# A change to a kernel

A Trainium2 kernel in Tile. Each change is traced through the code before it is run; then its result is given, and at the end why.

## The inputs

From the reference program:

~~~python
kernel_name = 'mk_conv_seq_d4_conv_nchw64_434d3b'
~~~

The reference program's inputs, by name, type and shape:

~~~text
x: float32 [2, 64, 96, 96]
L0_conv_g_w: float32 [64, 64]
L0_conv_g_b: float32 [64]
L0_conv_theta_w: float32 [64, 64]
L0_conv_theta_b: float32 [64]
L0_conv_phi_w: float32 [64, 64]
L0_conv_phi_b: float32 [64]
L0_conv_w_w: float32 [64, 64]
L0_conv_w_b: float32 [64]
L0_conv_bn_gamma: float32 [64]
L0_conv_bn_beta: float32 [64]
L0_conv_bn_mean: float32 [64]
L0_conv_bn_var: float32 [64]
L1_conv_dwh_w: float32 [64, 1, 3, 1]
L1_conv_dwh_b: float32 [64]
L1_conv_dww_w: float32 [64, 1, 1, 3]
L1_conv_dww_b: float32 [64]
L1_conv_conv_w: float32 [64, 64, 1, 1]
L1_conv_conv_b: float32 [64]
L1_conv_bn_g: float32 [64]
L1_conv_bn_b: float32 [64]
L1_conv_bn_m: float32 [64]
L1_conv_bn_v: float32 [64]
L1_conv_ln_g: float32 [64]
L1_conv_ln_b: float32 [64]
L1_conv_in_proj_w: float32 [256, 64]
L1_conv_convd_w: float32 [128, 1, 4]
L1_conv_convd_b: float32 [128]
L1_conv_x_proj_w: float32 [36, 128]
L1_conv_dt_proj_w: float32 [128, 4]
L1_conv_dt_proj_b: float32 [128]
L1_conv_A_log: float32 [128, 16]
L1_conv_Dp: float32 [128]
L1_conv_out_proj_w: float32 [64, 128]
L2_conv_norm_w: float32 [4, 64]
L2_conv_in_proj_w: float32 [4, 256, 64]
L2_conv_conv_w: float32 [4, 128, 1, 4]
L2_conv_conv_b: float32 [4, 128]
L2_conv_x_proj_w: float32 [4, 36, 128]
L2_conv_dt_proj_w: float32 [4, 128, 4]
L2_conv_dt_proj_b: float32 [4, 128]
L2_conv_A_log: float32 [4, 128, 16]
L2_conv_Dp: float32 [4, 128]
L2_conv_out_proj_w: float32 [4, 64, 128]
L2_conv_tlin_w: float32 [128, 64]
L2_conv_tlin_b: float32 [64]
L2_conv_flin_w: float32 [128, 64]
L2_conv_flin_b: float32 [64]
L3_conv_conv_w: float32 [72, 64]
~~~

## The kernel

This version passes the check below. Parts that the changes do not touch are left out, as marked.

~~~python
from contextlib import ExitStack
from types import SimpleNamespace
import numpy as np
import concourse.bass as bass
import concourse.tile as tile
from concourse import mybir
from concourse._compat import with_exitstack
from concourse.masks import make_identity
FP = mybir.dt.float32
AF = mybir.ActivationFunctionType
ALU = mybir.AluOpType
AX = mybir.AxisListType
PSUM = bass.MemoryType.PSUM
P = 128
B, C, H, W = 2, 64, 96, 96
L = H * W
EPS = 1e-5
NB = 512
D_STATE, DT_RANK, D_CONV = 16, 4, 4
HALF = 4 * W
CH = 2 * HALF
SEQS = CH // W
NMAMBA = 5
# ... lines 24 to 35 left out
def offsets(spec):
    at, n = {}, 0
    for name, width in spec:
        at[name] = (n, n + width)
# ... lines 40 to 43 left out
def rows_of(b):
    return slice(b * C, (b + 1) * C)
def setup(ctx, tc, x, cols, mats, dtw):
    nc = tc.nc
    const = ctx.enter_context(tc.tile_pool(name="const", bufs=1))
    big = ctx.enter_context(tc.tile_pool(name="big", bufs=1))
# ... lines 50 to 52 left out
    k.dtw = const.tile([DT_RANK, NMAMBA * P], FP, name="dtw")
# ... lines 54 to 56 left out
    k.xa = big.tile([P, L], FP, name="xa")
    k.xb = big.tile([P, L], FP, name="xb")
    step = L // 6
    for i in range(6):
        nc.sync.dma_start(out=k.xa[:, bass.ts(i, step)], in_=x[:, bass.ts(i, step)])
    k.ident = const.tile([P, P], FP, name="ident")
    make_identity(nc, k.ident)
    k.mean_c = const.tile([P, P], FP, name="mean_c")
# ... lines 65 to 67 left out
    k.eps = const.tile([P, 1], FP, name="eps")
# ... lines 69 to 71 left out
    k.col = lambda name, rows=slice(0, P): k.cols[rows, COL_AT[name][0] : COL_AT[name][1]]
    k.mat = lambda name, rows=slice(0, P): k.mats[rows, MAT_AT[name][0] : MAT_AT[name][1]]
    return k
def batch_norm(k, name, gamma, beta, mean, var, before):
    nc = k.nc
    sd = k.const.tile([P, 1], FP, name=f"{name}_sd")
    scale = k.const.tile([P, 1], FP, name=f"{name}_scale")
    bias = k.const.tile([P, 1], FP, name=f"{name}_bias")
    nc.scalar.activation(sd, k.col(var), AF.Sqrt, bias=k.eps)
    nc.vector.reciprocal(scale, sd)
    nc.vector.tensor_mul(scale, scale, k.col(gamma))
    nc.vector.tensor_sub(bias, k.col(before), k.col(mean))
    nc.vector.scalar_tensor_tensor(bias, bias, scale, k.col(beta), ALU.mult, ALU.add)
    return scale, bias
def layer0(k, x):
    nc, tc = k.nc, k.tc
    scale, bias = batch_norm(k, "bn0", "bn0_gamma", "bn0_beta", "bn0_mean", "bn0_var", "w_b")
    bad = layer0_direct(k, scale, bias)
    with tc.If(nc.values_load(bad, min_val=0, max_val=1) > 0):
        nc.sync.dma_start(out=k.xa, in_=x)
        layer0_general(k, scale, bias)
def layer0_direct(k, scale, bias):
    nc, tc = k.nc, k.tc
    KEYS = L // P
    FW = 3 * NB
    NBLK = L // NB
    low, high = 1e-26, 1e30
    with (
        tc.tile_pool(name="att", bufs=1) as att,
        tc.tile_pool(name="att_e", bufs=6) as ep,
        tc.tile_pool(name="att_w", bufs=2) as wp,
        tc.tile_pool(name="att_f", bufs=2, space=PSUM) as pf,
        tc.tile_pool(name="att_y", bufs=1, space=PSUM) as py,
        tc.tile_pool(name="att_m", bufs=1, space=PSUM) as pm,
    ):
# ... lines 107 to 112 left out
        for b in range(B):
# ... lines 114 to 117 left out
            for i in range(NBLK):
                blk = bass.ts(i, NB)
                p = pf.tile([P, FW], FP, tag="f", name="proj")
                x4 = k.xa[rows, blk].rearrange("p (m n) -> p m n", m=4)
                nc.tensor.matmul(p[:, :NB], lhsT=theta_w[rows].rearrange("p a c -> p (a c)"), rhs=k.xa[rows, blk], start=True, stop=True)
                for j in range(2):
                    nc.tensor.matmul(
                        p[rows_of(j), NB : NB + 2 * P].rearrange("p (m n) -> p m n", m=2),
                        lhsT=k.mat("phi_w", rows),
# ... lines 127 to 130 left out
                for j in range(4):
                    nc.tensor.matmul(
                        p[:, 2 * NB + j * C : 2 * NB + (j + 1) * C],
                        lhsT=k.xa[rows, bass.ts(4 * i + j, P)],
                        rhs=k.mat("g_w", rows),
# ... lines 136 to 138 left out
                nc.scalar.activation(theta[:, blk], p[:, :NB], AF.Identity, bias=k.col("theta_b"))
                nc.vector.tensor_scalar(phi[:, bass.ts(i, 2 * P)], p[:, NB : NB + 2 * P], k.col("phi_b"), None, ALU.add)
                nc.vector.tensor_add(
                    g[:, 4 * i : 4 * i + 4],
                    p[:, 2 * NB : 2 * NB + 4 * C].rearrange("p (j c) -> p j c", j=4),
                    k.mat("g_b").unsqueeze(1).to_broadcast([P, 4, C]),
                )
            def scores(i, pair):
                fs = [pf.tile([P, FW], FP, tag="f", name="f_exp") for _ in range(2)]
                for j in range(6):
                    m = 6 * pair + j
                    at = rows_of(m % 2)
                    nc.tensor.matmul(
                        fs[j // 3][:, bass.ts(j % 3, NB)],
                        lhsT=phi[at, bass.ts(m // 2, P)],
                        rhs=theta[at, bass.ts(i, NB)],
                        start=True,
                        stop=True,
                    )
                es = []
                for f in fs:
                    e = ep.tile([P, FW], FP, tag="e", name="e")
                    nc.scalar.activation(e, f, AF.Exp)
                    es.append(e)
                return es
            def values(y, pair, es):
                for j in range(6):
                    m = 6 * pair + j
                    nc.tensor.matmul(
                        y[rows_of(m % 2)],
                        lhsT=g[:, m, :],
                        rhs=es[j // 3][:, bass.ts(j % 3, NB)],
                        start=m < 2,
                        stop=m >= KEYS - 2,
                    )
            def project(i, acc, ys):
# ... lines 175 to 188 stand in the diff
            NPAIR = KEYS // 6
            steps = [(i, pair) for i in range(NBLK) for pair in range(NPAIR)]
            blocks = {}
            def finish(i, pair, es):
                if pair == 0:
# ... lines 194 to 200 stand in the diff
                if pair == 0:
                    blocks[i] = SimpleNamespace(acc=wp.tile([P, FW], FP, tag="acc", name="acc_e"))
                acc = blocks[i].acc
                es = scores(i, pair)
                if last is not None:
                    finish(*last)
                if pair == 0:
                    nc.vector.tensor_add(acc, es[0], es[1])
                else:
                    for e in es:
                        nc.vector.tensor_add(acc, acc, e)
                last = i, pair, es
                if pair == 1 and i:
                    project(i - 1, blocks[i - 1].acc, blocks[i - 1].ys)
            finish(*last)
            project(NBLK - 1, acc, blocks[NBLK - 1].ys)
        worst = att.tile([P, 1], FP, name="worst")
        nc.vector.tensor_reduce(worst, ok, AX.X, ALU.min)
        bad = k.const.tile([P, 1], mybir.dt.int32, name="bad")
        nc.vector.tensor_scalar(bad, worst, 0.5, None, ALU.is_lt)
        return bad[:1]
def layer0_general(k, scale, bias):
    nc, tc = k.nc, k.tc
    KR = 96
    KEYS = L // P
    FW = 3 * NB
    NBLK = L // NB
    with (
        tc.tile_pool(name="att", bufs=1) as att,
        tc.tile_pool(name="att_e", bufs=3) as ep,
        tc.tile_pool(name="att_w", bufs=2) as wp,
        tc.tile_pool(name="att_f", bufs=2, space=PSUM) as pf,
        tc.tile_pool(name="att_y", bufs=1, space=PSUM) as py,
        tc.tile_pool(name="att_m", bufs=1, space=PSUM) as pm,
    ):
# ... lines 236 to 238 left out
        for b in range(B):
            rows = rows_of(b)
            theta = att.tile([KR, L], FP, tag="theta", name=f"theta{b}")
            phi = att.tile([KR, L], FP, tag="phi", name=f"phi{b}")
            g = k.xb.rearrange("p (m c) -> p m c", m=KEYS)
# ... lines 244 to 247 left out
            for i in range(NBLK):
                blk = bass.ts(i, NB)
                p = pf.tile([P, FW], FP, tag="f", name="proj")
                nc.tensor.matmul(p[:C, :NB], lhsT=k.mat("theta_w", rows), rhs=k.xa[rows, blk], start=True, stop=True)
                nc.tensor.matmul(p[:C, NB : 2 * NB], lhsT=k.mat("phi_w", rows), rhs=k.xa[rows, blk], start=True, stop=True)
                for j in range(4):
                    nc.tensor.matmul(
                        p[:, 2 * NB + j * C : 2 * NB + (j + 1) * C],
                        lhsT=k.xa[rows, bass.ts(4 * i + j, P)],
# ... lines 257 to 267 left out
            def maxima(i):
                pt = pm.tile([P, NB], FP, tag="m", name="maxrow")
                for st in range(4):
                    mx = wp.tile([P, L // FW], FP, tag="mx", name="mx")
                    for mt in range(L // FW):
                        f = pf.tile([P, FW], FP, tag="f", name="f_max")
                        for j in range(3):
                            nc.tensor.matmul(
                                f[:, bass.ts(j, NB)],
                                lhsT=theta[:, bass.ts(4 * i + st, P)],
                                rhs=phi[:, bass.ts(3 * mt + j, NB)],
# ... lines 279 to 281 left out
                        nc.vector.reduce_max(mx[:, mt : mt + 1], f, axis=AX.X)
                    nc.vector.tensor_reduce(negmax[st][:, C : C + 1], mx, AX.X, ALU.max, negate=True)
                    nc.tensor.matmul(pt[: C + 1, bass.ts(st, P)], lhsT=negmax[st], rhs=k.ident, start=True, stop=True)
                nc.vector.tensor_copy(theta[C : C + 1, bass.ts(i, NB)], pt[C : C + 1])
            def attend(i):
                y = py.tile([P, NB], FP, tag="y", name="y_att")
                def values(mt, e):
                    for j in range(3):
                        m = 3 * mt + j
                        nc.tensor.matmul(y, lhsT=g[:, m, :], rhs=e[:, bass.ts(j, NB)], start=m == 0, stop=m == KEYS - 1)
                last = None
                for mt in range(KEYS // 3):
                    f = pf.tile([P, FW], FP, tag="f", name="f_exp")
                    for j in range(3):
                        nc.tensor.matmul(
                            f[:, bass.ts(j, NB)],
                            lhsT=phi[:, bass.ts(3 * mt + j, P)],
                            rhs=theta[:, bass.ts(i, NB)],
                            start=True,
                            stop=True,
                        )
                    e = ep.tile([P, FW], FP, tag="e", name="e")
                    nc.scalar.activation(e, f, AF.Exp)
                    if last is not None:
                        values(*last)
                    last = mt, e
                values(*last)
                inv = wp.tile([C, NB], FP, tag="inv", name="inv")
                nc.vector.reciprocal(inv, y[C:])
                yn = wp.tile([C, NB], FP, tag="yn", name="yn")
                nc.vector.tensor_mul(yn, y[:C], inv)
                return yn
            def project(i, yn):
                po = pm.tile([P, NB], FP, tag="m", name="po_att")
                nc.tensor.matmul(po[rows], lhsT=k.mat("w_w", slice(0, C)), rhs=yn, start=True, stop=True)
                t = wp.tile([P, NB], FP, tag="t", name="t_att")
                nc.scalar.activation(t[rows], po[rows], AF.Identity, bias=bias[rows], scale=scale[rows])
                out = k.xa[rows, bass.ts(i, NB)]
                nc.gpsimd.tensor_add(out, out, t[rows])
            maxima(0)
            yn = None
            for i in range(NBLK):
                if i + 1 < NBLK:
                    maxima(i + 1)
                if yn is not None:
# ... lines 327 to 339 stand in the diff
    t = SimpleNamespace()
    t.member = pool.tile([P, 8], FP, name="member")
    nc.vector.reduce_sum(t.member, k.ident.rearrange("p (g i) -> p i g", i=8), axis=AX.X)
    t.group = pool.tile([P, 2, G], FP, name="group")
    for j in range(2):
        nc.vector.reduce_sum(t.group[:, j], k.ident.rearrange("p (g i) -> p g i", i=8), axis=AX.X)
    t.turned = pool.tile([P, G, G], FP, name="turned")
# ... lines 347 to 410 stand in the diff
        self.k, self.nc, self.t = k, k.nc, tables
        self.wk, self.dram, self.ps_b, self.ps_x, self.ps_y, self.ps_m = wk, dram, ps_b, ps_x, ps_y, ps_m
    def work(self, tag, n=CH, **kw):
        return self.wk.tile([P, n], FP, tag=tag, name=tag, **kw)
    @staticmethod
# ... lines 416 to 479 stand in the diff
        nc.gpsimd.tensor_add(dt, dt, log)
        yield
        yield
        nc.gpsimd.tensor_mul(e, dt, u.xc)
        if not u.carry:
            first = W - 1 if u.rev else 0
            nc.gpsimd.memset(dt.rearrange("p (n t) -> p n t", t=W)[:, :, first : first + 1], 1e30)
        yield
        yield
        u.rows = self.dram.tile([2 * P, 2 * CH], FP, tag="rows", name="rows")
        for j in range(2):
            nc.sync.dma_start(out=u.rows[j * P : (j + 1) * P], in_=both)
    def read(self, u, step):
        u.dtu[step] = self.work("spread", 2 * CH, bufs=6)
        self.nc.sync.dma_start(out=u.dtu[step], in_=u.rows[8 * step : 8 * step + P])
    def decay(self, u, step):
        da = u.dtu[step][:, :CH]
        self.nc.scalar.activation(da, da, AF.Exp, scale=u.w.rates[:, step : step + 1])
    def shared(self, u):
        sides, u.B = self.two(self.ps_b, "b", "B")
        for j, p in enumerate(sides):
            self.nc.tensor.matmul(p, lhsT=u.w.bc[0], rhs=u.xc[:, bass.ts(j, HALF)], start=True, stop=True)
    def scan(self, u, step):
        nc = self.nc
        da, x = u.dtu[step][:, :CH], u.dtu[step][:, CH:]
        _, bx = self.two(self.ps_x, "x", "bx")
        nc.vector.tensor_mul(bx, x, u.B)
        h = u.h[step] = self.work("h", bufs=8)
        way = slice(None, None, -1) if u.rev else slice(None)
        first = u.carry[:, step : step + 1] if u.carry else 0.0
        nc.vector.tensor_tensor_scan(h[:, way], da[:, way], bx[:, way], first, ALU.mult, ALU.add)
        if u.carry:
            nc.gpsimd.tensor_copy(first, h[:, CH - 1 :])
        nc.gpsimd.tensor_mul(h, h, u.C)
# ... lines 514 to 576 stand in the diff
        tc.tile_pool(name="ssm_x", bufs=1, space=PSUM),
# ... lines 578 to 724 stand in the diff
    ):
        pad = wp.tile([P, HP, WP], FP, name="pad")
        nc.scalar.copy(pad[:, 1 : H + 1, 1 : W + 1], img)
        nc.gpsimd.tensor_copy(pad[:, 0:1, 1 : W + 1], img[:, 1:2, :])
        nc.gpsimd.tensor_copy(pad[:, HP - 1 :, 1 : W + 1], img[:, H - 2 : H - 1, :])
# ... lines 730 to 736 stand in the diff
        nc.tensor.matmul(pf, lhsT=gap, rhs=k.mat("filt_w"), start=True, stop=True)
        filt = wp.tile([P, TAPS, G], FP, name="filt")
        nc.scalar.activation(filt, pf.rearrange("p (g t) -> p t g", g=G), AF.Tanh)
        nc.vector.tensor_mul(filt, filt, k.mat("group").unsqueeze(1).to_broadcast([P, TAPS, G]))
        taps = wp.tile([P, TAPS], FP, name="taps")
        nc.vector.reduce_sum(taps, filt, axis=AX.X)
        n = H // 4
        for r in range(0, H, n):
            a = acc[:, r : r + n, :]
            for t in range(TAPS):
                i, j = divmod(t, 3)
                nc.vector.scalar_tensor_tensor(
                    a,
                    pad[:, r + i : r + i + n, j : j + W],
                    taps[:, t : t + 1],
                    img[:, r : r + n, :] if t == 0 else a,
# ... lines 753 to 765 stand in the diff
    return np.concatenate([v, v], axis=0)
MAMBA_ARGS = ("in_proj_w", "conv_w", "conv_b", "x_proj_w", "dt_proj_w", "dt_proj_b", "A_log", "Dp", "out_proj_w")
def laid_out(a):
    vec = {
        n: twice(a[f"L0_conv_{m}"])
        for n, m in (
            ("theta_b", "theta_b"),
            ("phi_b", "phi_b"),
            ("w_b", "w_b"),
            ("bn0_gamma", "bn_gamma"),
            ("bn0_beta", "bn_beta"),
            ("bn0_mean", "bn_mean"),
            ("bn0_var", "bn_var"),
        )
    }
    for n, m in (("bn1_g", "bn_g"), ("bn1_b", "bn_b"), ("bn1_m", "bn_m"), ("bn1_v", "bn_v")):
        vec[n] = twice(a[f"L1_conv_{m}"])
    for n in ("dwh_w", "dww_w", "dwh_b", "dww_b", "conv_b", "ln_g", "ln_b"):
        vec[n] = twice(a[f"L1_conv_{n}"])
    for n in ("tlin_b", "flin_b"):
        vec[n] = twice(a[f"L2_conv_{n}"])
    mat = {n: twice(a[f"L0_conv_{n}"].T) for n in ("theta_w", "phi_w", "g_w", "w_w")}
    mat["g_b"] = np.broadcast_to(a["L0_conv_g_b"], (P, C))
    mat["tlin_w"], mat["flin_w"] = a["L2_conv_tlin_w"], a["L2_conv_flin_w"]
    mat["conv_w"] = np.zeros((P, P), np.float32)
    for b in range(B):
        mat["conv_w"][rows_of(b), rows_of(b)] = a["L1_conv_conv_w"].reshape(C, C).T
    mat["filt_w"] = twice(a["L3_conv_conv_w"].T)
    mat["group"] = np.equal(np.arange(P)[:, None] % C // 8, np.arange(8)).astype(np.float32)
    dtw = []
    for i in range(NMAMBA):
        if i:
            p = {n: a[f"L2_conv_{n}"][i - 1] for n in MAMBA_ARGS}
            vec[f"norm_w{i}"] = twice(a["L2_conv_norm_w"][i - 1])
        else:
            p = {n: a[f"L1_conv_{'convd' + n[4:] if n.startswith('conv') else n}"] for n in MAMBA_ARGS}
        vec[f"convd_w{i}"] = p["conv_w"].reshape(P, D_CONV)
        for n, m in (("convd_b", "conv_b"), ("dt_b", "dt_proj_b"), ("Dp", "Dp")):
            vec[f"{n}{i}"] = p[m].reshape(P, 1)
        vec[f"A_log{i}"] = p["A_log"]
        mat[f"in_w{i}"] = twice(p["in_proj_w"].T)
        mat[f"x_w{i}"] = p["x_proj_w"].T
        mat[f"out_w{i}"] = p["out_proj_w"].T
        dtw.append(p["dt_proj_w"].T)
    return {
        "x": np.ascontiguousarray(a["x"].reshape(P, L)),
        "cols": np.concatenate([vec[n] for n, _ in COLS], axis=1),
        "mats": np.concatenate([mat[n] for n, _ in MATS], axis=1),
        "dtw": np.concatenate(dtw, axis=1),
    }
def kernel(**inputs):
    import concourse.bacc as bacc
    from concourse.bass_utils import run_bass_kernel_spmd
    arrays = laid_out({n: np.asarray(v) for n, v in inputs.items()})
# ... lines 820 to 829 left out
~~~

## The check

Each version is built for the chip and then run in the instruction-level simulator with its race detector on. The run must end, and the outputs must be finite and agree with the reference within bounds. A version can fail by a data race, a semaphore race, a deadlock, NaN or inf, wrong values, a read of memory that it has not written, or a refusal by the build. The simulator fills memory that was never written with NaN and refuses most reads of bytes that still belong to an earlier tile. Tile gives a tile its slot at its first write; tiles of one tag take their slots in the order in which the code first writes them, while other ready work may be reordered; a deadlock over slots is found when the kernel is built.

## Change 1, to the kernel above

~~~diff
--- before.py
+++ after.py
@@ -175,14 +175,14 @@
                 po = pm.tile([P, NB], FP, tag="m", name="sums")
                 for j in range(3):
                     nc.tensor.matmul(po, lhsT=ones, rhs=acc[:, bass.ts(j, NB)], start=j == 0, stop=j == 2)
-                inv = wp.tile([P, NB], FP, tag="inv", name="inv")
+                inv = wp.tile([P, NB], FP, tag="inv", bufs=1, name="inv")
                 nc.vector.scalar_tensor_tensor(ok, po, high, ok, ALU.is_le, ALU.mult)
                 nc.vector.scalar_tensor_tensor(ok, po, low, ok, ALU.is_ge, ALU.mult)
                 nc.vector.reciprocal(inv, po)
                 nc.vector.tensor_mul(inv, inv, ys)
                 po = pm.tile([P, NB], FP, tag="m", name="po_att")
                 nc.tensor.matmul(po[rows], lhsT=k.mat("w_w"), rhs=inv, start=True, stop=True)
-                t = wp.tile([P, NB], FP, tag="t", name="t_att")
+                t = wp.tile([P, NB], FP, tag="t", bufs=1, name="t_att")
                 nc.scalar.activation(t[rows], po[rows], AF.Identity, bias=bias[rows], scale=scale[rows])
                 out = k.xa[rows, bass.ts(i, NB)]
                 nc.gpsimd.tensor_add(out, out, t[rows])
@@ -194,7 +194,7 @@
                     blocks[i].y = py.tile([P, NB], FP, tag="y", name="y_att")
                 values(blocks[i].y, pair, es)
                 if pair == NPAIR - 1:
-                    blocks[i].ys = wp.tile([P, NB], FP, tag="ys", name="ys")
+                    blocks[i].ys = wp.tile([P, NB], FP, tag="ys", bufs=1, name="ys")
                     nc.vector.tensor_copy(blocks[i].ys, blocks[i].y)
             last = None
             for i, pair in steps:
@@ -327,13 +327,18 @@
                     project(i - 1, yn)
                 yn = attend(i)
             project(NBLK - 1, yn)
-def inverse_root(k, wp, mean_square):
-    n = mean_square.shape[1]
-    sd = wp.tile([P, n], FP, tag="sd", name="sd")
-    k.nc.scalar.activation(sd, mean_square, AF.Sqrt, bias=k.eps)
-    inv = wp.tile([P, n], FP, tag="inv", name="inv_sd")
-    k.nc.vector.reciprocal(inv, sd)
-    return inv
+class Carver:
+    def __init__(self, whole):
+        self.whole, self.at = whole, 0
+    def tile(self, shape, dtype, name=None):
+        n = int(np.prod(shape[1:]))
+        t = self.whole[: shape[0], self.at : self.at + n]
+        self.at += n
+        if len(shape) == 3:
+            t = t.rearrange("p (a b) -> p a b", b=shape[2])
+        if len(shape) == 4:
+            t = t.rearrange("p (a b c) -> p a b c", b=shape[2], c=shape[3])
+        return t
 def mamba_tables(k, pool):
     nc = k.nc
     G = P // 8
@@ -347,64 +352,68 @@
     two = t.group.rearrange("p j g -> p (j g)")
     for n in range(G):
         nc.vector.tensor_copy(t.turned[:, n], two[:, G - n : 2 * G - n])
-    twice = pool.tile([P, 2, P], FP, name="twice")
-    nc.vector.tensor_copy(twice, k.ident.unsqueeze(1).to_broadcast([P, 2, P]))
-    twice = twice.rearrange("p j c -> p (j c)")
-    t.gather = [twice[:, P - 8 * n : 2 * P - 8 * n] for n in range(G)]
+    pair = pool.tile([P, 2, P], FP, name="pair")
+    nc.vector.tensor_copy(pair, k.ident.unsqueeze(1).to_broadcast([P, 2, P]))
+    pair = pair.rearrange("p j c -> p (j c)")
+    t.gather = [pair[:, P - 8 * n : 2 * P - 8 * n] for n in range(G)]
+    t.centre = pool.tile([P, P], FP, name="centre")
+    nc.vector.tensor_sub(t.centre, k.ident, k.mean_c)
+    t.placed = pool.tile([P, D_STATE, 8], FP, name="placed")
+    t.rates = pool.tile([P, G, G], FP, name="turned_rates")
     return t
-def mamba_weights(k, pool, ps, tables, i):
+def mamba_weights(k, w, pool, product, tables, i):
     nc = k.nc
-    def product(lhsT, rhs, m, n):
-        p = ps.tile([P, 2 * NB], FP, tag="m", name="mm")
-        nc.tensor.matmul(p[:m, :n], lhsT=lhsT, rhs=rhs, start=True, stop=True)
-        return p[:m, :n]
+    G = P // 8
     a = pool.tile([P, D_STATE], FP, name=f"A{i}")
     nc.scalar.activation(a, k.col(f"A_log{i}"), AF.Exp)
     nc.vector.tensor_scalar_mul(a, a, -1.0)
-    placed = pool.tile([P, D_STATE, 8], FP, tag="placed", name="placed")
     nc.vector.tensor_mul(
-        placed,
+        tables.placed,
         tables.member.unsqueeze(1).to_broadcast([P, D_STATE, 8]),
         a.unsqueeze(2).to_broadcast([P, D_STATE, 8]),
     )
-    G = P // 8
-    all_rates = product(placed.rearrange("p s i -> p (s i)"), tables.group[:, 0], P, G)
-    turned = pool.tile([P, G, G], FP, tag="turned_rates", name="turned_rates")
-    nc.vector.tensor_mul(turned, tables.turned, all_rates.unsqueeze(1).to_broadcast([P, G, G]))
-    rates = pool.tile([P, G], FP, name=f"rates{i}")
-    nc.vector.reduce_sum(rates, turned, axis=AX.X)
+    p = product(tables.placed.rearrange("p s i -> p (s i)"), tables.group[:, 0], P, G)
+    yield
+    nc.vector.tensor_mul(tables.rates, tables.turned, p.unsqueeze(1).to_broadcast([P, G, G]))
+    w.rates = pool.tile([P, G], FP, name=f"rates{i}")
+    nc.vector.reduce_sum(w.rates, tables.rates, axis=AX.X)
     in_w = k.mat(f"in_w{i}")
     if i:
         nc.vector.tensor_scalar_mul(in_w, in_w, k.col(f"norm_w{i}"))
+    yield
     conv_w = k.col(f"convd_w{i}")
-    taps = pool.tile([P, D_CONV, P], FP, name=f"taps{i}")
+    w.taps = pool.tile([P, D_CONV, P], FP, name=f"taps{i}")
     for j in range(D_CONV):
-        row = product(conv_w[:, j : j + 1].to_broadcast([P, P]), k.ident, P, P)
-        nc.vector.tensor_mul(taps[:, j], in_w[:, :P], row)
+        p = product(conv_w[:, j : j + 1].to_broadcast([P, P]), k.ident, P, P)
+        yield
+        nc.vector.tensor_mul(w.taps[:, j], in_w[:, :P], p)
+        yield
     x_w = k.mat(f"x_w{i}")
     low = pool.tile([DT_RANK, P], FP, name=f"low{i}")
-    nc.vector.tensor_copy(low, product(x_w[:, :DT_RANK], k.ident, DT_RANK, P))
-    step = pool.tile([P, P], FP, name=f"step{i}")
-    nc.vector.tensor_copy(step, product(low, k.dtw[:, bass.ts(i, P)], P, P))
+    p = product(x_w[:, :DT_RANK], k.ident, DT_RANK, P)
+    yield
+    nc.vector.tensor_copy(low, p)
+    yield
+    p = product(low, k.dtw[:, bass.ts(i, P)], P, P)
+    yield
+    w.step = pool.tile([P, P], FP, name=f"step{i}")
+    nc.vector.tensor_copy(w.step, p)
+    w.direct = pool.tile([P, P], FP, name=f"direct{i}")
+    nc.vector.tensor_scalar_mul(w.direct, k.ident, k.col(f"Dp{i}"))
     bc = pool.tile([P, 2, D_STATE, 8], FP, name=f"bc{i}")
     for j in range(2):
         at = DT_RANK + j * D_STATE
         nc.vector.tensor_copy(bc[:, j], x_w[:, at : at + D_STATE].unsqueeze(2).to_broadcast([P, D_STATE, 8]))
-    return SimpleNamespace(
-        rates=rates,
-        taps=taps,
-        gate_w=in_w[:, P:],
-        step=step,
-        bc=[bc[:, j].rearrange("p s i -> p (s i)") for j in range(2)],
-        conv_b=k.col(f"convd_b{i}"),
-        dt_b=k.col(f"dt_b{i}"),
-        Dp=k.col(f"Dp{i}"),
-        out_w=k.mat(f"out_w{i}"),
-    )
+    w.gate_w = in_w[:, P:]
+    w.bc = [bc[:, j].rearrange("p s i -> p (s i)") for j in range(2)]
+    w.conv_b, w.dt_b = k.col(f"convd_b{i}"), k.col(f"dt_b{i}")
+    w.out_w = k.mat(f"out_w{i}")
+    yield
 class Mamba:
     STEPS = P // 8
-    HEAD = 8
-    TAIL = 5
+    HEAD = 4
+    OUTPUT = 2
+    TAIL = 13
     READ = 4
     DECAY = 2
     def __init__(self, k, tables, wk, dram, ps_b, ps_x, ps_y, ps_m):
@@ -416,64 +425,116 @@
     def two(pool, tag, name):
         p = pool.tile([P, 2 * NB], FP, tag=tag, name=name)
         return [p[:, NB - HALF : NB], p[:, NB : NB + HALF]], p[:, NB - HALF : NB + HALF]
-    def mm(self, lhsT, rhs, rows=slice(0, P)):
+    def product(self, lhsT, rhs, m, n):
+        p = self.ps_m.tile([P, 2 * NB], FP, tag="m", name="mm")[:m, :n]
+        self.nc.tensor.matmul(p, lhsT=lhsT, rhs=rhs, start=True, stop=True)
+        return p
+    def mm(self, terms, rows=slice(0, P)):
         sides, whole = self.two(self.ps_m, "m", "mm")
         for j, p in enumerate(sides):
-            self.nc.tensor.matmul(p[rows], lhsT=lhsT, rhs=rhs[:, bass.ts(j, HALF)], start=True, stop=True)
-        return whole
+            for n, (lhsT, rhs) in enumerate(terms):
+                x = rhs(j)
+                o = p[rows]
+                if len(x.shape) == 3:
+                    o = o.rearrange("p (n t) -> p n t", n=x.shape[1])
+                self.nc.tensor.matmul(o, lhsT=lhsT, rhs=x, start=n == 0, stop=n == len(terms) - 1)
+        return whole[rows]
+    @staticmethod
+    def halves(t):
+        return lambda j: t[:, bass.ts(j, HALF)]
     def convolved(self, u):
         rows = rows_of(u.b)
+        x = u.norm.x[rows]
         sides, whole = self.two(self.ps_m, "m", "conv")
-        xb = self.k.xb[rows]
         for half, p in enumerate(sides):
-            c0 = u.c0 + half * HALF
+            c0 = D_CONV - 1 + half * HALF
             for j in range(D_CONV):
                 lhsT = u.w.taps[rows, D_CONV - 1 - j]
                 flags = dict(start=j == 0, stop=j == D_CONV - 1)
                 if u.carry:
-                    lost = j if c0 == 0 else 0
-                    self.nc.tensor.matmul(p[:, lost:], lhsT=lhsT, rhs=xb[:, c0 + lost - j : c0 + HALF - j], **flags)
+                    self.nc.tensor.matmul(p, lhsT=lhsT, rhs=x[:, c0 - j : c0 + HALF - j], **flags)
                     continue
                 p3 = p.rearrange("p (n t) -> p n t", t=W)
-                x3 = xb[:, c0 : c0 + HALF].rearrange("p (n t) -> p n t", t=W)
+                x3 = x[:, c0 : c0 + HALF].rearrange("p (n t) -> p n t", t=W)
                 late, early = slice(j, W), slice(0, W - j)
                 o, i = (early, late) if u.rev else (late, early)
                 self.nc.tensor.matmul(p3[:, :, o], lhsT=lhsT, rhs=x3[:, :, i], **flags)
         return whole
+    def normed(self, u):
+        nc, n = self.nc, u.norm
+        rows = rows_of(u.b)
+        if n.done:
+            for _ in range(4):
+                yield
+            return
+        n.done = True
+        n.x = self.work("xn", D_CONV - 1 + CH)
+        sq = self.work("sq", bufs=1)[rows]
+        x = n.x[rows, D_CONV - 1 :]
+        mean = self.k.mean_c[rows, rows]
+        if u.carry:
+            p = self.mm([(self.t.centre[rows, rows], self.halves(u.image))], rows)
+            yield
+            nc.scalar.activation(sq, p, AF.Square)
+            nc.scalar.copy(x, p)
+            p = self.mm([(mean, self.halves(sq))], rows)
+        else:
+            yield
+            seq = u.image.shape
+            nc.scalar.activation(sq.rearrange("p (n t) -> p n t", n=seq[1]), u.image, AF.Square)
+            p = self.mm([(mean, self.halves(sq))], rows)
+        yield
+        nc.scalar.activation(sq, p, AF.Ln, bias=self.k.eps[rows])
+        nc.scalar.activation(sq, sq, AF.Exp, scale=-0.5)
+        if u.carry:
+            before = n.x[rows, : D_CONV - 1]
+            if n.before is None:
+                nc.gpsimd.memset(before, 0.0)
+            else:
+                nc.gpsimd.tensor_copy(before, n.before.x[rows, CH:])
+            nc.gpsimd.tensor_mul(x, x, sq)
+        else:
+            split = lambda t: t.rearrange("p (n t) -> p n t", n=seq[1])
+            nc.gpsimd.tensor_mul(split(x), u.image, split(sq))
+        yield
+        if u.carry:
+            nc.scalar.activation(x, x, AF.Identity, bias=self.k.col("ln_b", rows), scale=self.k.col("ln_g", rows))
+        yield
     def head(self, u):
         nc, w = self.nc, u.w
         rows = rows_of(u.b)
+        yield from self.normed(u)
         raw = self.work("raw", 2 * CH, bufs=3)
         u.xc, u.gate = raw[:, :CH], raw[:, CH:]
         p = self.convolved(u)
         yield
         nc.scalar.activation(u.xc, p, AF.Identity, bias=w.conv_b)
-        p = self.mm(w.gate_w[rows], self.k.xb[rows, u.c0 : u.c0 + CH])
+        p = self.mm([(w.gate_w[rows], self.halves(u.norm.x[rows, D_CONV - 1 :]))])
         yield
         nc.scalar.copy(u.gate, p)
         nc.scalar.activation(raw, raw, AF.Silu)
         nc.scalar.preload_act_table_set("natural_log_exp_and_others")
         yield
         yield
-        v = self.mm(w.step, u.xc)
+        v = self.mm([(w.step, self.halves(u.xc))])
         yield
         both = self.work("dtu", 2 * CH, bufs=1)
         dt, e = both[:, :CH], both[:, CH:]
         log, kept = self.work("log", bufs=1), self.work("kept", bufs=1)
         nc.scalar.activation(e, v, AF.Abs, bias=w.dt_b)
         nc.scalar.activation(dt, v, AF.Relu, bias=w.dt_b)
-        p = self.mm(w.bc[1], u.xc)
         yield
         nc.scalar.activation(e, e, AF.Exp, scale=-1.0)
         nc.scalar.activation(kept, e, AF.Identity, bias=1.0)
         nc.scalar.activation(kept, kept, AF.Identity, bias=self.k.minus)
         yield
         nc.scalar.activation(log, e, AF.Ln, bias=1.0)
+        nc.gpsimd.tensor_sub(kept, e, kept)
+        yield
+        p = self.mm([(w.bc[1], self.halves(u.xc))])
+        yield
         u.C = self.work("C")
         nc.scalar.copy(u.C, p)
-        nc.gpsimd.tensor_sub(kept, e, kept)
-        yield
-        yield
         nc.gpsimd.tensor_add(log, log, kept)
         yield
         yield
@@ -514,63 +575,99 @@
     def gather(self, u, step):
         if step == 0:
             u.y_sides, u.y_all = self.two(self.ps_y, "y", "y_ssm")
+            for j, p in enumerate(u.y_sides):
+                self.nc.tensor.matmul(p, lhsT=u.w.direct, rhs=u.xc[:, bass.ts(j, HALF)], start=True, stop=False)
         for j, p in enumerate(u.y_sides):
             self.nc.tensor.matmul(
                 p,
                 lhsT=self.t.gather[step],
                 rhs=u.h[step][:, bass.ts(j, HALF)],
-                start=step == 0,
+                start=False,
                 stop=step == self.STEPS - 1,
             )
     def output(self, u):
-        y = u.y = self.work("yg", bufs=3)
-        self.nc.vector.scalar_tensor_tensor(y, u.xc, u.w.Dp, u.y_all, ALU.mult, ALU.add)
+        y = u.y = self.work("yg")
+        self.nc.scalar.copy(y, u.y_all)
         self.nc.gpsimd.tensor_mul(y, y, u.gate)
-    def run(self, units):
+    def tail(self, u):
+        if not u.last:
+            return
+        rows = rows_of(u.b)
+        p = self.mm([(lhsT, rhs(one)) for one in u.last for lhsT, rhs in one.out], rows)
+        yield
+        if u.lin_b is None:
+            self.nc.scalar.copy(u.image, p)
+        else:
+            p = p.rearrange("p (n t) -> p n t", n=SEQS)
+            self.nc.scalar.activation(u.image, p, AF.Identity, bias=u.lin_b)
+    def run(self, units, first, other):
         for u in units:
             u.dtu, u.h = {}, {}
         steps = [(u, s) for u in units for s in range(self.STEPS)]
         at = lambda n: steps[n] if n < len(steps) else None
         unit = lambda i: units[i] if i < len(units) else None
-        for _ in self.head(units[0]):
+        head = self.head(units[0])
+        for _ in first:
+            for _ in range(3):
+                next(head, None)
+        for _ in head:
             pass
         for n in range(self.READ):
             self.read(*steps[n])
         for n in range(self.DECAY):
             self.decay(*steps[n])
         self.shared(units[0])
-        head = self.head(units[1])
+        heads, tail = [self.head(units[1])], iter(())
         for _ in range(self.STEPS - self.HEAD):
-            next(head)
-        tail = iter(())
+            next(heads[0], None)
         for n, (u, s) in enumerate(steps):
             i = n // self.STEPS
             if s == self.HEAD and unit(i + 2):
-                head = self.head(unit(i + 2))
+                heads = [*heads[-1:], self.head(unit(i + 2))]
             if s == self.TAIL and i:
-                tail = units[i - 1].tail(units[i - 1])
+                tail = self.tail(units[i - 1])
             if at(n + self.READ):
                 self.read(*at(n + self.READ))
             if at(n + self.DECAY):
                 self.decay(*at(n + self.DECAY))
             self.scan(u, s)
-            for late in {3: (), 4: (4,), 5: (4, 3)}.get(s, (3,)):
+            for late in {2: (), 3: (3, 2)}.get(s, (2,)):
                 if n >= late:
                     self.gather(*steps[n - late])
-            if s == 3 and i:
+            if s == self.OUTPUT and i:
                 self.output(units[i - 1])
-            next(head, None)
+            for one in heads:
+                next(one, None)
             next(tail, None)
+            if s in (2, 3, 6, 7, 10, 11):
+                next(other, None)
             if s == self.STEPS - 1 and unit(i + 1):
                 self.shared(unit(i + 1))
-        for late in range(13, 16):
+        for late in (14, 15):
             self.gather(units[-1], late)
         self.output(units[-1])
-        for _ in units[-1].tail(units[-1]):
+        for _ in self.tail(units[-1]):
             pass
-def mamba_pools(tc):
-    return (
-        tc.tile_pool(name="ssm_w", bufs=1),
+def prepare(k):
+    tc = k.tc
+    k.tables = mamba_tables(k, k.const)
+    k.weights = [SimpleNamespace() for _ in range(NMAMBA)]
+    with tc.tile_pool(name="prep_ps", bufs=2, space=PSUM) as ps:
+        def product(lhsT, rhs, m, n):
+            p = ps.tile([P, NB], FP, tag="m", name="mm")[:m, :n]
+            k.nc.tensor.matmul(p, lhsT=lhsT, rhs=rhs, start=True, stop=True)
+            return p
+        for _ in mamba_weights(k, k.weights[0], k.const, product, k.tables, 0):
+            pass
+def layers1_2(k):
+    nc, tc = k.nc, k.tc
+    scale, bias = batch_norm(k, "bn1", "bn1_g", "bn1_b", "bn1_m", "bn1_v", "conv_b")
+    dwh, dww = k.col("dwh_w"), k.col("dww_w")
+    centre = k.const.tile([P, 1], FP, name="dw_centre")
+    dwb = k.const.tile([P, 1], FP, name="dw_b")
+    nc.vector.scalar_tensor_tensor(centre, dwh[:, 1:2], 1.0, dww[:, 1:2], ALU.add, ALU.add)
+    nc.vector.tensor_add(dwb, k.col("dwh_b"), k.col("dww_b"))
+    pools = (
         tc.tile_pool(name="ssm", bufs=2),
         tc.tile_pool(name="ssm_d", bufs=2, space=bass.MemoryType.DRAM),
         tc.tile_pool(name="ssm_b", bufs=1, space=PSUM),
@@ -578,147 +675,99 @@
         tc.tile_pool(name="ssm_y", bufs=1, space=PSUM),
         tc.tile_pool(name="ssm_m", bufs=1, space=PSUM),
     )
-def layer1(k):
-    nc, tc = k.nc, k.tc
-    scale, bias = batch_norm(k, "bn1", "bn1_g", "bn1_b", "bn1_m", "bn1_v", "conv_b")
-    img = [t.rearrange("p (h w) -> p h w", w=W) for t in (k.xa, k.xb)]
-    dwh, dww = k.col("dwh_w"), k.col("dww_w")
-    centre = k.const.tile([P, 1], FP, name="dw_centre")
-    dwb = k.const.tile([P, 1], FP, name="dw_b")
-    nc.vector.scalar_tensor_tensor(centre, dwh[:, 1:2], 1.0, dww[:, 1:2], ALU.add, ALU.add)
-    nc.vector.tensor_add(dwb, k.col("dwh_b"), k.col("dww_b"))
-    nc.vector.tensor_scalar(k.xb, k.xa, centre, dwb, ALU.mult, ALU.add)
-    for src, dst, tap in (
-        (img[0][:, : H - 1], img[1][:, 1:], dwh[:, 0:1]),
-        (img[0][:, 1:], img[1][:, : H - 1], dwh[:, 2:3]),
-        (img[0][:, :, : W - 1], img[1][:, :, 1:], dww[:, 0:1]),
-        (img[0][:, :, 1:], img[1][:, :, : W - 1], dww[:, 2:3]),
-    ):
-        nc.vector.scalar_tensor_tensor(dst, src, tap, dst, ALU.mult, ALU.add)
-    with (
-        tc.tile_pool(name="ln", bufs=2) as wp,
-        tc.tile_pool(name="ln_ps", bufs=2, space=PSUM) as pp,
-    ):
-        for i in range(L // NB):
-            blk = bass.ts(i, NB)
-            seq = k.xa[:, blk]
-            pc = pp.tile([P, NB], FP, tag="pc", name="pc")
-            nc.tensor.matmul(pc, lhsT=k.mat("conv_w"), rhs=k.xb[:, blk], start=True, stop=True)
-            nc.scalar.activation(seq, pc, AF.Relu, bias=bias, scale=scale)
-            mu = pp.tile([P, NB], FP, tag="mu", name="mu")
-            nc.tensor.matmul(mu, lhsT=k.mean_c, rhs=seq, start=True, stop=True)
-            d = wp.tile([P, NB], FP, tag="d", name="d")
-            nc.vector.tensor_sub(d, seq, mu)
-            sq = wp.tile([P, NB], FP, tag="sq", name="sq")
-            nc.scalar.activation(sq, d, AF.Square)
-            var = pp.tile([P, NB], FP, tag="var", name="var")
-            nc.tensor.matmul(var, lhsT=k.mean_c, rhs=sq, start=True, stop=True)
-            nc.gpsimd.tensor_mul(d, d, inverse_root(k, wp, var))
-            nc.scalar.activation(k.xb[:, blk], d, AF.Identity, bias=k.col("ln_b"), scale=k.col("ln_g"))
-    with ExitStack() as pools:
-        ws, *rest = [pools.enter_context(p) for p in mamba_pools(tc)]
-        tables = mamba_tables(k, ws)
-        m = Mamba(k, tables, *rest)
-        w = mamba_weights(k, ws, m.ps_m, tables, 0)
-        carries = []
+    with ExitStack() as stack:
+        m = Mamba(k, k.tables, *[stack.enter_context(p) for p in pools])
+        def first():
+            n = 2 * CH // W
+            x = k.xa.rearrange("p (h w) -> p h w", w=W)
+            for r in range(0, H, n):
+                d = m.work("raw", 2 * CH, bufs=3)
+                d3 = d.rearrange("p (h w) -> p h w", w=W)
+                nc.vector.tensor_scalar(d3, x[:, r : r + n], centre, dwb, ALU.mult, ALU.add)
+                top, end = max(r, 1), min(r + n, H - 1)
+                for src, dst, tap in (
+                    (x[:, top - 1 : r + n - 1], d3[:, top - r :], dwh[:, 0:1]),
+                    (x[:, r + 1 : end + 1], d3[:, : end - r], dwh[:, 2:3]),
+                    (x[:, r : r + n, : W - 1], d3[:, :, 1:], dww[:, 0:1]),
+                    (x[:, r : r + n, 1:], d3[:, :, : W - 1], dww[:, 2:3]),
+                ):
+                    nc.vector.scalar_tensor_tensor(dst, src, tap, dst, ALU.mult, ALU.add)
+                for j, (ps, tag) in enumerate(((m.ps_b, "b"), (m.ps_y, "y"), (m.ps_x, "x"))):
+                    p = ps.tile([P, 2 * NB], FP, tag=tag, name="pc")[:, :NB]
+                    nc.tensor.matmul(p, lhsT=k.mat("conv_w"), rhs=d[:, bass.ts(j, NB)], start=True, stop=True)
+                    out = k.xb[:, r * W + j * NB : r * W + (j + 1) * NB]
+                    nc.scalar.activation(out, p, AF.Relu, bias=bias, scale=scale)
+                yield
+        carver = Carver(k.xa)
+        def joined(which, lin_w, to):
+            p = m.ps_m.tile([P, 2 * NB], FP, tag="m", name="mm")
+            for d in range(2):
+                lhsT = k.mat(f"out_w{which[d]}")
+                nc.tensor.matmul(p[rows_of(d), :P], lhsT=lhsT, rhs=k.ident, start=True, stop=True)
+            yield
+            turned = carver.tile([P, P], FP)
+            nc.vector.tensor_copy(turned, p[:, :P])
+            yield
+            for d in range(2):
+                p = m.product(turned[rows_of(d)], k.mat(lin_w, rows_of(d)), P, C)
+                yield
+                nc.vector.tensor_copy(to[d], p)
+                yield
+            fold = carver.tile([P, 2, C], FP)
+            for d in range(2):
+                nc.vector.tensor_add(fold[:, d], k.ident[:, :C], k.ident[:, C:])
+            p = m.product(fold.rearrange("p a c -> p (a c)"), k.mat(lin_w), P, C)
+            yield
+            nc.vector.tensor_add(to[2], fold[:, 0], p)
+            yield
+        joins = [[carver.tile([P, C], FP) for _ in range(3)] for _ in range(2)]
+        layer2 = (((1, 2), "tlin_w", "tlin_b"), ((3, 4), "flin_w", "flin_b"))
+        def other():
+            for (which, lin_w, _), to in zip(layer2, joins):
+                for i in which:
+                    yield from mamba_weights(k, k.weights[i], carver, m.product, k.tables, i)
+                yield from joined(which, lin_w, to)
+        units = []
         for b in range(B):
-            state = ws.tile([P, D_STATE], FP, name=f"state{b}")
+            rows = rows_of(b)
+            state = k.const.tile([P, D_STATE], FP, name=f"state{b}")
             nc.gpsimd.memset(state, 0.0)
-            carries.append(state)
-        def tail(u):
-            rows = rows_of(u.b)
-            p = m.mm(w.out_w, u.y, rows=rows)
-            yield
-            yield
-            out = k.xa[rows, u.c0 : u.c0 + CH]
-            nc.vector.tensor_add(out, out, p[rows])
-        units = [
-            SimpleNamespace(w=w, b=b, c0=c0, rev=False, carry=carries[b], tail=tail)
-            for c0 in range(0, L, CH)
-            for b in range(B)
-        ]
+            norm = None
+            for c0 in range(0, L, CH):
+                norm = SimpleNamespace(done=False, before=norm)
+                image = k.xb[rows, c0 : c0 + CH]
+                u = SimpleNamespace(w=k.weights[0], b=b, rev=False, carry=state, norm=norm, image=image, lin_b=None)
+                u.out = [
+                    (k.mat("out_w0"), lambda one: m.halves(one.y)),
+                    (k.ident[rows, rows], lambda one: m.halves(one.image)),
+                ]
+                u.last = [u]
+                units.append(u)
+        for (which, _, lin_b), to, order in zip(layer2, joins, ("p (t n) -> p n t", "p (n t) -> p n t")):
+            xs = k.xb.rearrange(order, n=W)
+            for b in range(B):
+                rows = rows_of(b)
+                for n in range(0, W, SEQS):
+                    norm = SimpleNamespace(done=False)
+                    image = xs[rows, n : n + SEQS, :]
+                    pair = []
+                    for d in range(2):
+                        u = SimpleNamespace(w=k.weights[which[d]], b=b, rev=d == 1, carry=None, norm=norm)
+                        u.image, u.lin_b, u.last = image, k.col(lin_b, rows), ()
+                        u.out = [(to[d], lambda one: m.halves(one.y))]
+                        pair.append(u)
+                    half = lambda one: lambda j: one.image[:, j * SEQS // 2 : (j + 1) * SEQS // 2, :]
+                    pair[1].out.append((to[2][rows], half))
+                    pair[1].last = pair
+                    units += pair
         with tc.manual_schedule():
-            m.run(units)
-def layer2(k):
-    for i, (lin_w, lin_b) in enumerate((("tlin_w", "tlin_b"), ("flin_w", "flin_b"))):
-        bi_mamba(k, (1 + 2 * i, 2 + 2 * i), along_h=not i, lin_w=lin_w, lin_b=lin_b)
-def bi_mamba(k, which, along_h, lin_w, lin_b):
-    nc, tc = k.nc, k.tc
-    order = "p (t n) -> p n t" if along_h else "p (n t) -> p n t"
-    xs = k.xa.rearrange(order, n=W)
-    with (
-        tc.tile_pool(name="rms", bufs=2) as wp,
-        tc.tile_pool(name="rms_ps", bufs=2, space=PSUM) as pp,
-    ):
-        n = HALF // W
-        for i in range(L // HALF):
-            blk = bass.ts(i, HALF)
-            sq = wp.tile([P, HALF], FP, tag="sq", name="sq")
-            nc.scalar.activation(sq, k.xa[:, blk], AF.Square)
-            ms = pp.tile([P, NB], FP, tag="ms", name="ms")
-            nc.tensor.matmul(ms[:, :HALF], lhsT=k.mean_c, rhs=sq, start=True, stop=True)
-            inv = inverse_root(k, wp, ms[:, :HALF])
-            if along_h:
-                out = k.xb.rearrange("p (w h) -> p h w", h=H)[:, bass.ts(i, n), :]
-                split = "p (h w) -> p h w"
-                nc.vector.tensor_mul(
-                    out, k.xa[:, blk].rearrange(split, h=n), inv.rearrange(split, h=n)
-                )
-            else:
-                nc.vector.tensor_mul(k.xb[:, blk], k.xa[:, blk], inv)
-    with ExitStack() as pools:
-        ws, *rest = [pools.enter_context(p) for p in mamba_pools(tc)]
-        tables = mamba_tables(k, ws)
-        m = Mamba(k, tables, *rest)
-        w = [mamba_weights(k, ws, m.ps_m, tables, i) for i in which]
-        join = []
-        turned = ws.tile([P, P], FP, name="turned")
-        p = m.ps_m.tile([P, 2 * NB], FP, tag="m", name="mm")
-        for d in range(2):
-            nc.tensor.matmul(p[rows_of(d), :P], lhsT=w[d].out_w, rhs=k.ident, start=True, stop=True)
-        nc.vector.tensor_copy(turned, p[:, :P])
-        for d in range(2):
-            p = m.ps_m.tile([P, 2 * NB], FP, tag="m", name="mm")
-            nc.tensor.matmul(p[:, :C], lhsT=turned[rows_of(d)], rhs=k.mat(lin_w, rows_of(d)), start=True, stop=True)
-            join.append(ws.tile([P, C], FP, name=f"join{d}"))
-            nc.vector.tensor_copy(join[d], p[:, :C])
-        fold = ws.tile([P, 2, C], FP, name="fold")
-        for d in range(2):
-            nc.vector.tensor_add(fold[:, d], k.ident[:, :C], k.ident[:, C:])
-        both = ws.tile([P, C], FP, name="both")
-        p = m.ps_m.tile([P, 2 * NB], FP, tag="m", name="mm")
-        nc.tensor.matmul(p[:, :C], lhsT=fold.rearrange("p a c -> p (a c)"), rhs=k.mat(lin_w), start=True, stop=True)
-        nc.vector.tensor_copy(both, p[:, :C])
-        def no_tail(u):
-            yield
-        def tail(u):
-            rows = rows_of(u.b)
-            n = HALF // W
-            x = xs[rows, u.c0 // W : u.c0 // W + SEQS, :]
-            sides, q = m.two(m.ps_m, "m", "lin")
-            for j, p in enumerate(sides):
-                for d, one in enumerate((u.forward, u)):
-                    nc.tensor.matmul(p[rows], lhsT=join[d], rhs=one.y[:, bass.ts(j, HALF)], start=d == 0, stop=False)
-                p3 = p[rows].rearrange("p (n t) -> p n t", n=n)
-                nc.tensor.matmul(p3, lhsT=both[rows], rhs=x[:, j * n : (j + 1) * n], start=False, stop=True)
-            yield
-            yield
-            q3 = q[rows].rearrange("p (n t) -> p n t", n=SEQS)
-            nc.vector.scalar_tensor_tensor(x, q3, k.col(lin_b, rows), x, ALU.add, ALU.add)
-        units = []
-        for c0 in range(0, L, CH):
-            for b in range(B):
-                f = SimpleNamespace(w=w[0], b=b, c0=c0, rev=False, carry=None, tail=no_tail)
-                r = SimpleNamespace(w=w[1], b=b, c0=c0, rev=True, carry=None, tail=tail, forward=f)
-                units += [f, r]
-        with tc.manual_schedule():
-            m.run(units)
+            m.run(units, first(), other())
 def layer3(k, out):
     nc, tc = k.nc, k.tc
     G, TAPS = 8, 9
     HP, WP = H + 2, W + 2
-    img = k.xa.rearrange("p (h w) -> p h w", w=W)
-    acc = k.xb.rearrange("p (h w) -> p h w", w=W)
+    img = k.xb.rearrange("p (h w) -> p h w", w=W)
+    acc = k.xa.rearrange("p (h w) -> p h w", w=W)
     with (
         tc.tile_pool(name="fil", bufs=1) as wp,
         tc.tile_pool(name="fil_ps", bufs=1, space=PSUM) as pp,
@@ -730,7 +779,7 @@
         nc.gpsimd.tensor_copy(pad[:, :, 0:1], pad[:, :, 2:3])
         nc.gpsimd.tensor_copy(pad[:, :, WP - 1 :], pad[:, :, WP - 3 : WP - 2])
         total = wp.tile([P, 1], FP, name="total")
-        nc.vector.reduce_sum(total, k.xa, axis=AX.X)
+        nc.vector.reduce_sum(total, k.xb, axis=AX.X)
         gap = wp.tile([P, P], FP, name="gap")
         nc.vector.tensor_scalar(gap, k.mean_c, total, float(C) / L, ALU.mult, ALU.mult)
         pf = pp.tile([P, G * TAPS], FP, name="pf")
@@ -753,13 +802,13 @@
                     ALU.mult,
                     ALU.add,
                 )
-            nc.sync.dma_start(out=out[:, r * W : (r + n) * W], in_=k.xb[:, r * W : (r + n) * W])
+            nc.sync.dma_start(out=out[:, r * W : (r + n) * W], in_=k.xa[:, r * W : (r + n) * W])
 @with_exitstack
 def conv_seq_kernel(ctx: ExitStack, tc: tile.TileContext, x, cols, mats, dtw, out):
     k = setup(ctx, tc, x, cols, mats, dtw)
+    prepare(k)
     layer0(k, x)
-    layer1(k)
-    layer2(k)
+    layers1_2(k)
     layer3(k, out)
 def twice(v):
     v = v.reshape(C, -1)
~~~

### Trace

1. Hunks in order.
- layer0_direct: tags `inv`, `t` and `ys` in `wp` drop from 2 slots to 1.
- `inverse_root` goes; `Carver` cuts views from one tile.
- `mamba_tables`: rename to `pair`; new `centre`, `placed`, `rates`.
- `mamba_weights` becomes a generator that fills `w`; new `w.direct`.
- `Mamba`: new step constants, `product`, `mm(terms)`, `normed` (tags `xn`, `sq`), reordered `head`, direct matmul in `gather`, ACT copy in `output`, `tail`, `run` with `first` and `other`.
- `prepare` runs before layer0; `layers1_2` joins three runs; image in `k.xb`, `k.xa` becomes scratch; layer3 swaps the two.

2. Slots in layer0. Can `ys` with one slot jam? `ys` of block i is written in `finish(i, 11)`, called at step (i+1, 0). `project(i, ...)` reads it at (i+1, 1). The next first write is at (i+2, 0). For i = 0, 1 and 17 the read precedes the next write; the last is read by the closing `project`. `inv` and `t` are written and last read inside one `project`. No cycle.

3. Space in layer0. Tables add (8+32+256+256+128+128+256) × 4 = 4256 bytes and weights 0 add (16+16+512+128+128+128+256) × 4 = 4736; three tags give back 6144. The net is about 2.8 KiB. The allocation of `phi` stands in left-out lines, so a total cannot be formed there.

4. Space in `layers1_2`, in bytes: raw 18432, xn 6208, sq 3072, dtu 6144, log and kept 6144, C 6144, spread 36864, h 24576, yg 6144: 113728. With xa and xb (73728) it is 187456. Constants: mats 2436 floats = 9744, dtw 2560, ident and mean_c 1024, cols about 576, tables and weights 8992, small columns about 500: 23396. The sum is 210852 against 224 − 16 KiB = 212992, the usable size the Trainium skill's SBUF page gives approximately. It fits, barely, provided the left-out constants hold nothing large. PSUM: four pools of two banks are 8.

5. Carver. Per weight set 1184 floats, four sets 4736; joins 6 × 64 = 384; turned and fold 2 × 256 = 512. Total 5632 of 9216. Could it overwrite `k.xa` while `first` still reads it? `for _ in first` is exhausted before the step loop that calls `next(other, None)`. The earlier `joins` calls form views only. Shapes: `bc` is [P,2,16,8], and the four-dimensional rearrange gets b=16, c=8. Closed.

6. `first`. n = 16 rows, six trips, 1536 columns each, three matmuls of 512 into tags b, y, x. Edges: r=0 has top=1, so `x[0:15]` goes to `d3[1:]`; r=80 has end=95, so `x[81:96]` goes to `d3[:15]`. Both match. Head 0 advances three segments per trip. Its `normed` reads xb columns 0 to 767 after trip 0 has written 0 to 1535.

7. Tag `raw` during `first`. Order: d0, d1, head 0's raw (segment 4, after trip 1), d2 to d5, raw of head 1. Head 0's raw lives until unit 0's output, so d4 must not need its slot. With strict rotation d4 would. The Tile scheduler takes slots from a free pool, so d2 to d5 share the other two, released by conv matmuls earlier in the code. Exact behaviour under `manual_schedule` is not printed; this remains a small risk.

8. Tag `m`, one slot, is the main question: does any first write come before the previous tile's reads in program order? Head segments, started at s=4, fall as follows: 0 at s4 (centre mm), 1 at s5 (read, variance mm), 2 at s6 (read), 4 at s8 (conv), 5 at s9 (read, gate mm), 6 at s10 (read), 8 at s12 (step mm), 9 at s13 (read), 12 at s0 (C mm), 13 at s1 (read), 19 at s7 (rows DMA). `tail` starts at s13 after the heads: mm at s13, read at s14. `other` runs last, at (2,3), (6,7), (10,11).

9. Parity of `other`. `mamba_weights`: write, read; four taps of write, read; low write, read; step write, read: 14 calls. `joined`: 8 calls, again write then read. Both are even, so writes land at s2, s6, s10 and reads at s3, s7, s11. At s6 segment 2 reads before `other` writes; at s10 segment 6 does. Every tile is read before the next write. In the prologue each head runs alone, and `first` does not use `m`. The twelve prologue calls leave head 1 at segment 12 for s0, in phase. No cycle.

10. Are the weights ready? `other` takes 2 × (28 + 8) = 72 calls at six per unit: done after unit 11. The first layer-2 unit is 24, whose head begins in unit 22.

11. Other slots. Rows written at s7 of unit i+1 are first read at s12 there. raw(i+2) comes after raw(i−1) is released at s2. C(i+2) is written at s1 of i+1, after C(i)'s last scan. `yg` has two: y(i−2) and y(i−1) are read by the tail at s13, and y(i) is written at s2 of the next unit. `xn`: the first write for unit i+2 at s5 of i needs xn(i), whose last read was unit i+1's boundary copy at s6 of i−1. Closed.

12. `gather`: s3 issues steps 0 and 1, s4 to s15 issue 2 to 13, s0 and s1 of the next unit issue 14 and 15, s2 none. `output` at s2 therefore sees all sixteen. The direct matmul has `start=True` once per half; the halves lie in different banks, so neither clears the other's bits, by the Trainium skill's PSUM rules.

13. Values. `normed` with carry: centre, square, mean, Ln, Exp(−0.5), affine; boundary columns come from `n.before.x[rows, CH:]`, three columns already affine, or a memset. Without carry, columns 0 to 2 stay unwritten, but `x3` starts at 3. `to[2]` is fold[:,0] plus the joined weight: residual plus linear. Dp now enters through a diagonal `w.direct`. Partition starts of lhsT and rhs agree (`ident[rows, rows]` with the image rows).

14. Data order in `k.xb`. Layer 1's b=0 units are 0 to 11, last tail in unit 12; layer 2 reads b=0 from unit 22. Second direction: b=0 is read from unit 70, its earlier tails done by unit 48; b=1 is read from unit 94, finished at unit 72. Chunks of one direction are disjoint. Layer3 reads xb and writes xa.

15. Legality. GpSimd touches only SBUF (`x`, `sq`, `y`, `u.gate`); PSUM goes through ACT or DVE with one PSUM input. The tail mixes K=128 and K=64 into one bank. The Trainium skill warns about concurrent writes from different row tiles there; the full-height matmul covers the rows of the smaller one, and it says matmuls start and complete in program order.

16. Weighing. The riskiest new access is the shared `m` slot among head, tail and `other`, closed by `if s in (2, 3, 6, 7, 10, 11):` with the even yield counts. What is left is the narrow space margin and the `raw` slots in `first`. No fault was found; the forecast is a pass.

Verdict before the run: it passes the check (chance of passing: 81 in 100).

### Result

The version passed the check. It also gave the right result on a Trainium2 chip.

## Why change 1 passed

A near version deadlocked:

~~~text
DeadlockException: Deadlock detected!
Tile mm_24180 (needed by I-24181, InstMatmult from kernel.py::441) is waiting for a slot of tag 'm' of pool 'ssm_m' (bufs=1); all of that tag's slots are held by mm_24167.
Tile spread_24263 (needed by I-24264, InstDMACopy from kernel.py::556) is waiting for a slot of tag 'spread' (without tag= or offset=, a tile's tag is its name) of pool 'ssm' (bufs=6); all of that tag's slots are held by spread_24169, spread_24183, spread_24204, spread_24219, spread_24235, spread_24249.
If the tiles on a line above must be live at the same time, raise bufs= for their tag or give some of them another tag.
  line 876, in kernel: with tile.TileContext(nc) as tc:
~~~

From that version to this one:

~~~diff
--- before.py
+++ after.py
@@ -401,5 +401,4 @@
     w.direct = pool.tile([P, P], FP, name=f"direct{i}")
     nc.vector.tensor_scalar_mul(w.direct, k.ident, k.col(f"Dp{i}"))
-    yield
     bc = pool.tile([P, 2, D_STATE, 8], FP, name=f"bc{i}")
     for j in range(2):
~~~

The fragile place is tag `m` of `ssm_m`: one slot shared by `head`, `tail` and `other`. `next(other, None)` runs at s 2, 3, 6, 7, 10, 11. `mamba_weights` makes 14 yields and `joined` 8, both even, so each `product` is written at 2, 6 or 10 and read at the next step, before the head needs the slot.

The near version's extra `yield` after `w.direct` makes 15. The second set then writes at 7, 11, 3 and reads at 10, 2, 6. By count, call 18 falls at s 11 of unit 2: it writes a `taps` product whose read waits until s 2 of the next unit. At s 12 the head's `v = self.mm(...)` wants the slot, which likely is the named pair `mm_24180` and `mm_24167`. The PE stops there, so `self.shared(unit(i + 1))` behind it never makes `u.B`. The scans of the next unit wait for that, ahead of the read on VectorE. The six held `spread` tiles fit the reads for its steps 0 to 5, and the seventh waits.

The rule, from the message and the code: with one slot, no later write may block work that the holder's read needs.

The trace in hindsight. The forecast was right. Steps 8 and 9 decided it: the segment table and the even counts, 14 and 8, keep each read ahead of the next write, and the near run breaks the count of 14. Step 7 slips: "Head 0's raw (segment 4, after trip 1)" names the `tile()` call; the first write, which takes the slot, is `nc.scalar.activation(u.xc, ...)` in segment 5, still after trip 1. The build settles its `raw` doubt and the narrow SBUF margin of step 4, which leaned on left-out constants. Step 3 left the layer0 total open; the build settles that too. The remaining recounts hold: 72 calls, 5632 floats, 210852 bytes. The correct chip result is consistent with step 15's order argument.

To carry over. When a generator that borrows a one-slot PSUM tag is stepped inside a fixed schedule, count its yields modulo the call pattern, and check that no later writer stops work which the pending read needs.
